# A change to a kernel

A Trainium2 kernel in raw Bass. Each change is traced through the code before it is run; then its result is given, and at the end why.

## The inputs

From the reference program:

~~~python
kernel_name = 'mk_cond_resid_d4_seqx_r4_8ca259'
~~~

The reference program's inputs, by name, type and shape:

~~~text
x: float32 [64, 64, 512]
itok_B_0_3: int32 [64]
itok_B_0_6: int32 [64]
itok_B_0_7: int32 [64]
itok_B_1_198: int32 [64]
L0_cond_W_base: float32 [512, 512]
L0_cond_Wt: float32 [512, 512]
L0_cond_A: float32 [4, 16, 512]
L0_cond_B_w: float32 [4, 512, 16]
L0_cond_Wp: float32 [512, 512]
L0_cond_scaling: float32 [4]
L1_cond_W: float32 [512, 512]
L1_cond_A: float32 [8, 16, 512]
L1_cond_Bm: float32 [8, 512, 16]
L1_cond_scalings: float32 [8]
L2_cond_weights: float32 [8, 64, 64]
L3_cond_weights: float32 [200, 64, 64]
~~~

## The kernel

This version passes the check below. Parts that the changes do not touch are left out, as marked.

~~~python
from contextlib import ExitStack
import concourse.bass as bass
from concourse import mybir
ALU = mybir.AluOpType
ACT = mybir.ActivationFunctionType
F32 = mybir.dt.float32
F32R = mybir.dt.float32r
I32 = mybir.dt.int32
PART = 128
BATCH = 64
SEQ = 64
D = 512
RANK = 16
E0 = 4
E1 = 8
E2 = 8
E3 = 200
KC = D // PART
PAIRS = BATCH * SEQ // PART
QUAD = 4
QUADS = PAIRS // QUAD
R0 = E0 * RANK
R1 = E1 * RANK
EF = E0 * E1
ZR = 4 * RANK
def wait(eng, sem, value):
    if not isinstance(value, int) or value > 0:
        eng.wait_ge(sem, value)
def build(nc, x, e0_ids, e1_ids, e2_ids, e3_ids, w_base, w_t, a0, b0, w_p, s0, w1, a1, b1, s1, w2, w3, out):
    ctx = ExitStack()
    with ctx:
        def sb(name, shape, dt=F32, of=ctx):
            return of.enter_context(nc.sbuf_tensor(name, shape, dt))
        def sem(name):
            return ctx.enter_context(nc.semaphore(name))
        v_table = nc.dram_tensor("v_table", [R0 + R1, 2 * D], F32, kind="Internal").ap()
        ident = sb("ident", [PART, PART])
# ... lines 38 to 48 left out
        first = ExitStack()
# ... lines 50 to 54 left out
        wb_sb = sb("wb_sb", [PART, KC, D], of=second)
        wt_sb = sb("wt_sb", [PART, KC, D], of=second)
        second.close()
        u_sel = [sb(f"u_sel{n}", [PART, KC, 2, ZR // 2]) for n in range(2)]
        v_sel = [sb(f"v_sel{u}", [PART, 2, D], F32R) for u in range(QUAD)]
        third = ExitStack()
        wpT = sb("wpT", [PART, 2, KC, D], F32R, of=third)
        third.close()
        o_sb = sb("o_sb", [PART, QUAD, D])
        yy = [sb(f"yy{u}", [PART, KC, 2, PART], F32R) for u in range(QUAD)]
        wt = sb("wt", [PART, 2, KC, D], F32R)
        wb = sb("wb", [PART, 2, KC, D], F32R)
        g1 = sb("g1", [PART, 2, KC, D], F32R)
# ... lines 68 to 92 left out
        p_now = sb("p_now", [PART, QUAD, SEQ])
        w2_sel = sb("w2_sel", [PART, QUAD, SEQ])
        w3_now = sb("w3_now", [PART, QUAD, SEQ])
        x_raw = sb("x_raw", [PART, QUAD, D])
        z = sb("z", [PART, 2, PART], F32R)
        z_half = sb("z_half", [ZR, 2, SEQ])
        z_sum = sb("z_sum", [ZR, 2, SEQ])
        y_all = [sb(f"y_all{n}", [PART, KC, PART]) for n in range(2)]
        y_ps = ctx.enter_context(nc.psum_tensor("y_ps", [PART, 2, D], F32))
        o_ps = [ctx.enter_context(nc.psum_tensor(f"o_ps{n}", [PART, D], F32)) for n in range(2)]
        z_ps = ctx.enter_context(nc.psum_tensor("z_ps", [PART, D], F32))
        p_ps = ctx.enter_context(nc.psum_tensor("p_ps", [PART, D], F32))
        spare_ps = [ctx.enter_context(nc.psum_tensor(f"spare_ps{n}", [PART, D], F32)) for n in range(2)]
        bank = [y_ps[:, 0, :], p_ps[:, :], y_ps[:, 1, :], spare_ps[0][:, :],
                o_ps[0][:, :], o_ps[1][:, :], z_ps[:, :], spare_ps[1][:, :]]
        ones_set = sem("ones_set")
        ident_set = sem("ident_set")
        ident2_set = sem("ident2_set")
# ... lines 111 to 122 left out
        w3_plus = sem("w3_plus")
        setup_ps = sem("setup_ps")
        setup_act = sem("setup_act")
        setup_dve = sem("setup_dve")
# ... lines 127 to 130 left out
        x_in = [sem(f"x_in{h}") for h in range(2)]
        y_done, yh_set, yl_set = sem("y_done"), sem("yh_set"), sem("yl_set")
        z_halved, z_summed = sem("z_halved"), sem("z_summed")
        yf_set = sem("yf_set")
        u_placed = sem("u_placed")
        z_done, zh_set, zl_set = sem("z_done"), sem("zh_set"), sem("zl_set")
        v_in = [sem(f"v_in{u}") for u in range(QUAD)]
        v_twice = sem("v_twice")
        o_done, o_set = sem("o_done"), sem("o_set")
# ... lines 140 to 143 left out
        ORDER = {"g1_0": 0, "g1_1": 1, "g1_2": 2, "g1_3": 3, "wpT_0": 0, "wpT_1": 1, "wpT_2": 2, "wpT_3": 3,
                 "a1T": 0, "w2T": 1, "a0T": 2, "v0": 3, "v0T": 0, "v1": 1, "gu1T": 2, "cross": 3,
                 "v0g1": 0, "u0T": 1, "gu1": 0, "u0": 3, "up_0": 0, "up_1": 3, "up_2": 2, "up_3": 1,
                 "g01_0": 6, "g01_1": 4, "g01_2": 5, "g01_3": 7}
        ACT_STEPS = ["g1_0", "wb_high_0", "g1_1", "wb_high_1", "g1_2", "g1_3", "b0_high", "wb_high_2", "wb_high_3",
                     "wpT_0", "wpT_1", "wpT_2", "wpT_3", "a1T", "a0T", "wt_high", "v0", "v0T", "v1", "v1_high",
                     "gu1T", "cross_high", "v0g1", "u0T", "gu1", "u0",
                     "g01_0", "g01_1", "g01_2", "g01_3"]
        DVE_STEPS = ["g1_0", "wb_low_0", "g1_1", "wb_low_1", "g1_2", "g1_3", "b0_low", "wb_low_2", "wb_low_3",
# ... lines 153 to 156 left out
        ACT_DONE = {name: n + 1 for n, name in enumerate(ACT_STEPS)}
        DVE_DONE = {name: n + 1 for n, name in enumerate(DVE_STEPS)}
        place = {name: n for n, name in enumerate(ORDER)}
        def y_of(u):
            return y_ps[:, :, D // 2 * (u % 2):D // 2 * (u % 2) + D // 2].rearrange("p b (k t) -> p b k t", k=KC)
        def z_of(rows):
            return z_ps[rows, 0:2 * SEQ].rearrange("p (n t) -> p n t", n=2)
        def next_half(i, h):
            return i + (h + 1) // 2, (h + 1) % 2
        def bank_of(name):
            return bank[ORDER[name]]
        block = ctx.enter_context(nc.Block())
        @block.sync
        def _(sp):
# ... lines 171 to 173 left out
            def load_wb(k):
                sp.dma_start(wb_sb[:, k, :], wb_rows[:, k, :]).then_inc(wb_in[k], 16)
# ... lines 176 to 190 left out
            def load(i, h):
                wait(sp, y_done, QUAD * (i - 1) + 2 * h + 2)
                sp.dma_start(x_raw[:, 2 * h:2 * h + 2, :],
                             x_rows[:, bass.ds(QUAD * i + 2 * h, 2), :]).then_inc(x_in[h], 16)
            def store_last(u):
                sp.wait_ge(o_set, QUAD * (QUADS - 1) + u + 1)
                sp.dma_start(out_rows[:, PAIRS - QUAD + u, :], o_sb[:, u, :]).then_inc(o_out[u // 2], 16)
            def store(i, h):
                sp.wait_ge(o_set, QUAD * i + 2 * h + 2)
                sp.dma_start(out_rows[:, bass.ds(QUAD * i + 2 * h, 2), :],
                             o_sb[:, 2 * h:2 * h + 2, :]).then_inc(o_out[h], 16)
            for h in range(2):
                load(0, h)
            def fetch_v(i, u):
                wait(sp, o_done, QUAD * (i - 1) + u + 1)
                code = sp.value_load(ef_code[0:1, bass.ds(QUAD * i + u, 1)], min_val=0, max_val=(E0 * E1) ** 2 - 1)
                for b in range(2):
                    e = (code >> (5 * b)) & (E0 - 1)
                    f = (code >> (5 * b + 2)) & (E1 - 1)
                    for part, row in ((0, e * RANK), (1, f * RANK + R0)):
                        to = 32 * b + 16 * part
                        sp.dma_start(v_sel[u][to:to + RANK, :, :].rearrange("p h d -> p (h d)").bitcast(F32),
                                     v_table[bass.ds(row, RANK), :]).then_inc(v_in[u], 16)
            sp.wait_ge(setup_dve, DVE_DONE["v1_low"])
            sp.dma_start(v_table[R0:, :],
                         v1_parts[:, :, :].rearrange("p h d -> p (h d)").bitcast(F32)).then_inc(table_out, 16)
            sp.wait_ge(setup_dve, DVE_DONE["v0g1"])
            sp.dma_start(v_table[0:R0, :],
                         v0g1_parts[:, :, :].rearrange("p h d -> p (h d)").bitcast(F32)).then_inc(table_out, 16)
            sp.wait_ge(table_out, 32)
            sp.wait_ge(zero_set, 1 + QUAD)
            sp.wait_ge(code_set, 1)
            for u in range(QUAD):
                fetch_v(0, u)
            def half(i, h, loads=True):
                if loads:
                    load(i + 1 + h, 1 - h)
                for u in range(2 * h, 2 * h + 2):
                    fetch_v(i + 1, u)
                store(i, h)
            load(1, 0)
            for h in range(2):
                half(0, h)
            with sp.Fori(1, QUADS - 2) as i:
                for h in range(2):
                    half(i, h)
            for h in range(2):
                half(QUADS - 2, h, h == 0)
            for u in range(QUAD):
                store_last(u)
            for h in range(2):
                sp.wait_ge(o_out[h], 16 * (QUADS - 1) + 32)
        @block.gpsimd
        def _(pool):
            nc.gpsimd.memset(ident[:, :], 0.0).then_inc(ones_set, 1)
            nc.gpsimd.iota(lane[:, :], pattern=[[0, PAIRS]], base=0, channel_multiplier=1).then_inc(iota_set, 1)
            nc.gpsimd.memset(owner[:, :], 1.0).then_inc(ones_set, 1)
# ... lines 248 to 255 left out
            def gather_w3(pairs):
                for j in pairs:
                    pool.indirect_dma_start(
                        out=w3_all[:, j, :], out_offset=None, in_=w3_flat,
                        in_offset=bass.IndirectOffsetOnAxis(ap=w3_rows[:, j:j + 1], axis=0)
                    ).then_inc(w3_in[min(j // QUAD, 2)], 16)
            def place_u(i, u):
                code = pool.value_load(ef_code[0:1, bass.ds(QUAD * i + u, 1)], min_val=0, max_val=(E0 * E1) ** 2 - 1)
                for b in range(2):
                    for part, e in ((0, (code >> (5 * b)) & (E0 - 1)), (1, ((code >> (5 * b)) & (EF - 1)) + E0)):
                        nc.gpsimd.tensor_copy(
                            u_sel[u % 2][:, :, b, RANK * part:RANK * part + RANK],
                            u_tab[:, :, bass.ds(e, 1), :].rearrange("p k a r -> p k (a r)")
                        ).then_inc(u_placed, 1)
            def plus_wb(k):
                pool.wait_ge(wb_in[k], 16)
                blk = wb_sb[:, k, PART * k:PART * k + PART]
                nc.gpsimd.tensor_tensor(blk, blk, ident[:, :], ALU.add).then_inc(wb_plus, 1)
            for c in range(KC):
                pool.wait_ge(w1_in[c], 16)
                blk = w1_sb[:, c, PART * c:PART * c + PART]
                nc.gpsimd.tensor_tensor(blk, blk, ident[:, :], ALU.add).then_inc(w1_plus, 1)
# ... lines 278 to 287 left out
            gather_w3(range(QUAD, 2 * QUAD))
            pool.wait_ge(wt_split, 1)
            pool.wait_ge(setup_dve, DVE_DONE["wb_low_3"])
            for t in v_sel:
                nc.gpsimd.memset(t[:, 1, :].bitcast(F32), 0.0).then_inc(zero_set, 1)
            pool.wait_ge(code_set, 1)
            pool.wait_ge(setup_act, ACT_DONE["u0"])
            pool.wait_ge(setup_dve, DVE_DONE["up_3"])
            for u in range(2):
                place_u(0, u)
            for i in range(QUADS):
                for h in range(2):
                    to, part = next_half(i, h)
                    if to < QUADS:
                        pool.wait_ge(z_done, 2 * i + h + 1)
                        for u in range(2 * part, 2 * part + 2):
                            place_u(to, u)
                    if h == 0 and i < QUADS - 2:
                        pool.wait_ge(w3_plus, i + 2)
                        gather_w3(range(QUAD * (i + 2), QUAD * (i + 3)))
        @block.scalar
        def _(act):
            def read(name, dst, src):
                act.wait_ge(setup_ps, place[name] + 1)
                nc.scalar.activation(dst, src, ACT.Copy).then_inc(setup_act, 1)
            def high(dst, src):
                nc.scalar.activation(dst, src, ACT.Copy).then_inc(setup_act, 1)
            sc = nc.scalar
            sc.dma_start(s0_sb[:, :], s0.partition_broadcast(PART)).then_inc(b0_in, 16)
# ... lines 317 to 319 left out
            def high_wb(k):
                act.wait_ge(wb_plus, k + 1)
                high(wb[:, 0, k, :], wb_sb[:, k, :])
            def read_g1(k):
                read(f"g1_{k}", g1[:, 0, k, :], bank_of(f"g1_{k}"))
# ... lines 325 to 346 left out
            read("gu1T", gu1T[:, :], bank_of("gu1T"))
            act.wait_ge(setup_dve, DVE_DONE["cross"])
            high(cross[:, 0, :], cross_all[:, :, :, :].rearrange("p f e r -> p (f e r)"))
            read("v0g1", v0g1_parts[:, 0, :], bank_of("v0g1")[0:R0, :])
            read("u0T", u0T[0:R0, :], bank_of("u0T")[0:R0, :])
            read("gu1", gu1[:, :, :, :].rearrange("p k f r -> p (k f r)"), bank_of("gu1"))
            def high_y(i, u):
                act.wait_ge(yf_set, QUAD * i + u + 1)
                wait(act, o_done, QUAD * (i - 1) + u + 1)
                nc.scalar.activation(yy[u][:, :, 0, :], y_all[u % 2][:, :, :], ACT.Copy).then_inc(yh_set, 1)
            def copy_p(i):
                act.wait_ge(p_done, 2 * QUAD * (i + 1))
                wait(act, y_done, QUAD * i)
                nc.scalar.activation(p_now[:, :, :], p_ps[:, 0:QUAD * SEQ].rearrange("p (n d) -> p n d", d=SEQ),
                                     ACT.Copy).then_inc(p_set, 1)
            def double_v(i, u):
                act.wait_ge(v_in[u], 64 * (i + 1))
                wait(act, o_done, QUAD * (i - 1) + u + 1)
                nc.scalar.activation(v_sel[u][ZR:, 0, :], v_sel[u][0:ZR, 0, :].bitcast(F32),
                                     ACT.Copy).then_inc(v_twice, 1)
            def copy_out(i, u):
                act.wait_ge(o_done, QUAD * i + u + 1)
                wait(act, o_out[u // 2], 16 * i)
                nc.scalar.activation(o_sb[:, u, :], o_ps[u % 2][:, :], ACT.Copy).then_inc(o_set, 1)
            def half(i, h, last=False):
                to, part = next_half(i, h)
                more = not (last and h == 1)
                act.wait_ge(z_done, 2 * i + h + 1)
                wait(act, z_summed, 2 * i + h)
                nc.scalar.activation(z_half[:, :, :], z_of(slice(ZR, PART)), ACT.Copy).then_inc(z_halved, 1)
                act.wait_ge(z_summed, 2 * i + h + 1)
                wait(act, o_done, QUAD * i + 2 * h)
                for b in range(2):
                    rows, toks = slice(ZR // 2 * b, ZR // 2 * b + ZR // 2), slice(SEQ * b, SEQ * b + SEQ)
                    nc.scalar.activation(z[rows, :, toks], z_sum[rows, :, :], ACT.Copy).then_inc(zh_set, 1)
                if more:
                    for u in range(2 * part, 2 * part + 2):
                        high_y(to, u)
                if h == 0 and not last:
                    copy_p(i + 1)
                copy_out(i, 2 * h)
                if more:
                    for u in range(2 * part, 2 * part + 2):
                        double_v(to, u)
                copy_out(i, 2 * h + 1)
            read("u0", u_tab[:, :, 0:E0, :].rearrange("p k e r -> p k (e r)"),
                 bank_of("u0")[:, 0:KC * R0].rearrange("p (k r) -> p k r", k=KC))
            act.wait_ge(zero_set, 1)
            copy_p(0)
            for t in range(KC):
                read(f"g01_{t}", g01[:, 0, t, :], bank_of(f"g01_{t}"))
            act.wait_ge(zero_set, 1 + QUAD)
            for u in range(2):
                high_y(0, u)
            for u in range(2):
                double_v(0, u)
            for h in range(2):
                half(0, h)
            with act.Fori(1, QUADS - 1) as i:
                for h in range(2):
                    half(i, h)
            for h in range(2):
                half(QUADS - 1, h, last=True)
        @block.vector
        def _(dve):
            def link(ins):
                steps[0] += 1
                ins.then_inc(code_step, 1)
                dve.wait_ge(code_step, steps[0])
            steps = [0]
            def find_w3_rows():
# ... lines 418 to 428 left out
            def scale(n, b_in, b_sb, b_by, s_sb):
                dve.wait_ge(b_in, 32)
                nc.vector.tensor_tensor(b_by[:, :, :, :].rearrange("p s e r -> p e s r"), b_sb[:, :, :, :],
                                        s_sb[:, :].unsqueeze(2).unsqueeze(3).to_broadcast([PART, n, KC, RANK]),
                                        ALU.mult).then_inc(b_scaled, 1)
            def read(name, dst, src, in1, op):
                dve.wait_ge(setup_ps, place[name] + 1)
                nc.vector.tensor_tensor(dst, src, in1, op).then_inc(setup_dve, 1)
            def low(dst, src, high, ready):
                dve.wait_ge(setup_act, ACT_DONE[ready])
                nc.vector.tensor_tensor(dst, src, high.bitcast(F32), ALU.subtract).then_inc(setup_dve, 1)
            def read_low(name, dst, src, high):
                dve.wait_ge(setup_act, ACT_DONE[name])
                read(name, dst, src, high.bitcast(F32), ALU.subtract)
            def low_wb(k):
                low(wb[:, 1, k, :], wb_sb[:, k, :], wb[:, 0, k, :], f"wb_high_{k}")
            def low_g1(k):
                read_low(f"g1_{k}", g1[:, 1, k, :], bank_of(f"g1_{k}"), g1[:, 0, k, :])
# ... lines 447 to 490 left out
            low(v1_parts[:, 1, :], v1[:, :], v1_parts[:, 0, :], "v1_high")
            dve.wait_ge(ident2_set, 5)
            read("cross", cross_all[:, :, :, :],
                 bank_of("cross")[:, 0:R1].rearrange("p (f r) -> p f r", r=RANK)
                 .unsqueeze(2).to_broadcast([PART, E1, E0, RANK]),
                 owner0[:, :].unsqueeze(1).unsqueeze(3).to_broadcast([PART, E1, E0, RANK]), ALU.mult)
            low(cross[:, 1, :], cross_all[:, :, :, :].rearrange("p f e r -> p (f e r)"), cross[:, 0, :], "cross_high")
            def copy_y(i, u):
                dve.wait_ge(y_done, QUAD * i + u // 2 * 2 + 2)
                wait(dve, z_done, 2 * i + u // 2)
                wait(dve, yh_set, QUAD * i + u - 1)
                nc.vector.tensor_copy(y_all[u % 2][:, :, :].rearrange("p k (b t) -> p b k t", b=2),
                                      y_of(u)).then_inc(yf_set, 1)
            def low_y(i, u):
                dve.wait_ge(yh_set, QUAD * i + u + 1)
                wait(dve, o_done, QUAD * (i - 1) + u + 1)
                nc.vector.tensor_tensor(yy[u][:, :, 1, :], y_all[u % 2][:, :, :],
                                        yy[u][:, :, 0, :].bitcast(F32), ALU.subtract).then_inc(yl_set, 1)
            def sum_z(i, h):
                dve.wait_ge(z_halved, 2 * i + h + 1)
                wait(dve, zh_set, 2 * (2 * i + h))
                nc.vector.tensor_tensor(z_sum[:, :, :], z_of(slice(0, ZR)), z_half[:, :, :],
                                        ALU.add).then_inc(z_summed, 1)
            def low_z(i, h):
                dve.wait_ge(zh_set, 2 * (2 * i + h + 1))
                for b in range(2):
                    rows, toks = slice(ZR // 2 * b, ZR // 2 * b + ZR // 2), slice(SEQ * b, SEQ * b + SEQ)
                    nc.vector.tensor_tensor(z[ZR + ZR // 2 * b:ZR + ZR // 2 * (b + 1), :, toks], z_sum[rows, :, :],
                                            z[rows, :, toks].bitcast(F32), ALU.subtract).then_inc(zl_set, 1)
            def add_w3(i):
                if isinstance(i, int) and i < 2:
                    dve.wait_ge(w3_in[i], 16 * QUAD)
                else:
                    dve.wait_ge(w3_in[2], 16 * QUAD * (i - 1))
                wait(dve, p_done, 2 * QUAD * i)
                nc.vector.tensor_tensor(w3_now[:, :, :], w3_all[:, bass.ds(QUAD * i, QUAD), :], ident2[:, :].unsqueeze(1).to_broadcast([PART, QUAD, SEQ]),
                                        ALU.add).then_inc(w3_plus, 1)
            def load_g(i):
                return dve.value_load(g_code[0:1, bass.ds(i, 1)], min_val=0, max_val=E2 ** (2 * QUAD) - 1)
            def place_w2(i):
                wait(dve, p_done, 2 * QUAD * i)
                code = load_g(i)
                for u in range(QUAD):
                    for b in range(2):
                        g = (code >> (3 * (2 * u + b))) & (E2 - 1)
                        rows = slice(SEQ * b, SEQ * b + SEQ)
                        nc.vector.tensor_copy(w2_sel[rows, u, :],
                                              w2T[rows, bass.ds(g, 1), :].rearrange("p a c -> p (a c)")
                                              ).then_inc(w2_placed, 1)
            def half(i, h, ahead=True, more=True):
                to, part = next_half(i, h)
                sum_z(i, h)
                low_z(i, h)
                if more:
                    for u in range(2 * part, 2 * part + 2):
                        copy_y(to, u)
                    for u in range(2 * part, 2 * part + 2):
                        low_y(to, u)
                if h == 1 and ahead:
                    add_w3(i + 2)
                    place_w2(i + 2)
            add_w3(0)
            dve.wait_ge(setup_dve, DVE_DONE["w2T"])
            dve.wait_ge(code_set, 1)
            place_w2(0)
            read_low("v0g1", v0g1_parts[:, 1, :], bank_of("v0g1")[0:R0, :], v0g1_parts[:, 0, :])
            read_low("u0T", u0T[R0:, :], bank_of("u0T")[0:R0, :], u0T[0:R0, :])
            dve.wait_ge(setup_act, ACT_DONE["gu1"])
            for k in range(KC):
                read(f"up_{k}", u_tab[:, k, E0:, :].rearrange("p (f e) r -> p f e r", f=E1),
                     bank_of(f"up_{k}").rearrange("p (f e r) -> p f e r", f=E1, e=E0),
                     gu1[:, k, :, :].unsqueeze(2).to_broadcast([PART, E1, E0, RANK]), ALU.add)
            for t in range(KC):
                read_low(f"g01_{t}", g01[:, 1, t, :], bank_of(f"g01_{t}"), g01[:, 0, t, :])
            for u in range(2):
                copy_y(0, u)
            for u in range(2):
                low_y(0, u)
            sum_z(0, 0)
            low_z(0, 0)
            add_w3(1)
            place_w2(1)
            for u in range(2, QUAD):
                copy_y(0, u)
            for u in range(2, QUAD):
                low_y(0, u)
            half(0, 1)
            with dve.Fori(1, QUADS - 2) as i:
                for h in range(2):
                    half(i, h)
            for h in range(2):
                half(QUADS - 2, h, ahead=False)
            for h in range(2):
                half(QUADS - 1, h, ahead=False, more=h == 0)
        @block.tensor
        def _(pe):
            def free_bank(name):
                last = None
                for before in list(ORDER)[:place[name]]:
                    if ORDER[before] == ORDER[name]:
                        last = before
                if last in ACT_DONE:
                    pe.wait_ge(setup_act, ACT_DONE[last])
                if last in DVE_DONE:
                    pe.wait_ge(setup_dve, DVE_DONE[last])
            def mm(dst, lhsT, rhs, start, stop):
                return nc.tensor.matmul(dst, lhsT, rhs, start=start, stop=stop)
            def product(dst, lhsT, rhs, chunks=KC):
                for k in range(chunks):
                    for a, b in ((0, 0), (0, 1), (1, 0)):
                        last = mm(dst, lhsT(a, k), rhs(b, k), k == 0 and a == b == 0, k == chunks - 1 and a == 1)
                return last
            def flip(name, src, chunks, rows=PART):
                for k in range(chunks):
                    last = nc.tensor.transpose(bank_of(name)[:, rows * k:rows * k + rows],
                                               src[:, PART * k:PART * k + PART], ident[0:rows, 0:rows])
                last.then_inc(setup_ps, 1)
            def g01_step(k):
                pe.wait_ge(setup_dve, max(DVE_DONE[f"g1_{k}"], DVE_DONE[f"wb_low_{k}"]))
                for t in range(KC):
                    for a, b in ((0, 0), (0, 1), (1, 0)):
                        last = mm(bank_of(f"g01_{t}"), wb[:, a, k, PART * t:PART * t + PART], g1[:, b, k, :],
                                  k == 0 and a == b == 0, k == KC - 1 and a == 1)
                    if k == KC - 1:
                        last.then_inc(setup_ps, 1)
            def keep_warm(count):
                for _ in range(count):
                    nc.tensor.transpose(spare_ps[1][:, 0:PART], ident[:, :], ident[:, :])
            pe.wait_ge(ident_set, 1)
            keep_warm(16)
            for c in range(KC):
# ... lines 622 to 682 left out
            def token_ready(i):
                pe.wait_ge(w2_placed, 2 * QUAD * (i + 1))
                pe.wait_ge(w3_plus, i + 1)
                wait(pe, p_set, i)
            def token_mix(i):
                for u in range(QUAD):
                    for b in range(2):
                        rows = slice(SEQ * b, SEQ * b + SEQ)
                        mm(p_ps[rows, SEQ * u:SEQ * u + SEQ], w2_sel[rows, u, :], w3_now[rows, u, :],
                           True, True).then_inc(p_done, 1)
            def mix_ready(i, h):
                pe.wait_ge(x_in[h], 16 * (i + 1))
                pe.wait_ge(p_set, i + 1)
            def mix(h):
                for u in range(2 * h, 2 * h + 2):
                    for k in range(KC):
                        for half in range(2):
                            to = slice(SEQ * half, SEQ * half + SEQ)
                            col = D // 2 * (u % 2) + SEQ * k
                            d = PART * k + SEQ * half
                            for b in range(2):
                                rows = slice(SEQ * b, SEQ * b + SEQ)
                                last = mm(y_ps[to, b, col:col + SEQ], x_raw[rows, u, d:d + SEQ], p_now[rows, u, :],
                                          True, True)
                    last.then_inc(y_done, 1)
            def apply(i, u):
                n = u % 2
                wait(pe, o_set, QUAD * i + u - 1)
                pe.wait_ge(yl_set, QUAD * i + u + 1)
                for k in range(KC):
                    mm(o_ps[n][:, :], yy[u][:, k, 0, :], g01[:, 0, k, :], k == 0, False)
                    mm(o_ps[n][:, :], yy[u][:, k, 0, :], g01[:, 1, k, :], False, False)
                    mm(o_ps[n][:, :], yy[u][:, k, 1, :], g01[:, 0, k, :], False, False)
                pe.wait_ge(zl_set, 2 * (2 * i + u // 2 + 1))
                pe.wait_ge(v_twice, QUAD * i + u + 1)
                mm(o_ps[n][:, :], z[:, n, :], v_sel[u][:, 0, :], False, False)
                mm(o_ps[n][:, :], z[:, n, :], v_sel[u][:, 1, :], False, True).then_inc(o_done, 1)
            def half(i, h, first=False, last=False):
                to, part = next_half(i, h)
                more = not (last and h == 1)
                pe.wait_ge(yf_set, QUAD * i + 2 * h + 2)
                pe.wait_ge(u_placed, 4 * (QUAD * i + 2 * h + 2))
                if more:
                    mix_ready(to, part)
                if h == 0 and not first and not last:
                    token_ready(i + 1)
                wait(pe, z_summed, 2 * i + h)
                for n in range(2):
                    for k in range(KC // 2):
                        for s in range(2):
                            for b in range(2):
                                row = ZR * s + ZR // 2 * b
                                done = mm(z_ps[row:row + ZR // 2, SEQ * n:SEQ * n + SEQ], u_sel[n][:, 2 * k + s, b, :],
                                          y_all[n][:, 2 * k + s, SEQ * b:SEQ * b + SEQ], k == 0, k == KC // 2 - 1)
                done.then_inc(z_done, 1)
                if more:
                    mix(part)
                if h == 0 and not first and not last:
                    token_mix(i + 1)
                apply(i, 2 * h)
                if h == 0 and first:
                    token_ready(1)
                    token_mix(1)
                apply(i, 2 * h + 1)
            free_bank("gu1")
            pe.wait_ge(setup_act, ACT_DONE["gu1T"])
            flip("gu1", gu1T, KC)
            free_bank("u0")
            pe.wait_ge(setup_dve, DVE_DONE["u0T"])
            pe.wait_ge(ident2_set, 5)
            for k in range(KC):
# ... lines 754 to 756 left out
            for k in range(KC):
                free_bank(f"up_{k}")
                for b in range(2):
                    last = mm(bank_of(f"up_{k}"), u0T[:, PART * k:PART * k + PART], cross[:, b, :], b == 0, b == 1)
                last.then_inc(setup_ps, 1)
            g01_step(2)
            pe.wait_ge(setup_dve, DVE_DONE["up_3"])
            token_ready(0)
            token_mix(0)
            g01_step(3)
            mix_ready(0, 0)
            mix(0)
            pe.wait_ge(setup_dve, DVE_DONE["g01_3"])
            for h in range(2):
                half(0, h, first=True)
            with pe.Fori(1, QUADS - 1) as i:
                for h in range(2):
                    half(i, h)
            for h in range(2):
                half(QUADS - 1, h, last=True)
_INS = ['x', 'itok_B_0_3', 'itok_B_0_6', 'itok_B_0_7', 'itok_B_1_198',
        'L0_cond_W_base', 'L0_cond_Wt', 'L0_cond_A', 'L0_cond_B_w', 'L0_cond_Wp', 'L0_cond_scaling',
        'L1_cond_W', 'L1_cond_A', 'L1_cond_Bm', 'L1_cond_scalings', 'L2_cond_weights', 'L3_cond_weights']
def kernel(**inputs):
# ... lines 781 to 786 left out
    for name in _INS:
        a = _np.ascontiguousarray(inputs[name])
        arrays[f"in_{name}_dram"] = a
        args.append(nc.dram_tensor(f"in_{name}_dram", a.shape, _mybir.dt.from_np(a.dtype), kind="ExternalInput").ap())
    args.append(nc.dram_tensor("out_dram", (BATCH, SEQ, D), F32, kind="ExternalOutput").ap())
# ... lines 792 to 795 left out
~~~

## The check

Each version is built for the chip and then run in the instruction-level simulator with its race detector on. The run must end, and the outputs must be finite and agree with the reference within bounds. A version can fail by a data race, a semaphore race, a deadlock, NaN or inf, wrong values, a read of memory that it has not written, or a refusal by the build. The simulator fills memory that was never written with NaN and refuses most reads of bytes that still belong to an earlier tile.

## Change 1, to the kernel above

~~~diff
--- before.py
+++ after.py
@@ -55,7 +55,7 @@
         wb_sb = sb("wb_sb", [PART, KC, D], of=second)
         wt_sb = sb("wt_sb", [PART, KC, D], of=second)
         second.close()
-        u_sel = [sb(f"u_sel{n}", [PART, KC, 2, ZR // 2]) for n in range(2)]
+        u_sel = [sb(f"u_sel{u}", [PART, KC, 2, ZR // 2]) for u in range(QUAD)]
         v_sel = [sb(f"v_sel{u}", [PART, 2, D], F32R) for u in range(QUAD)]
         third = ExitStack()
         wpT = sb("wpT", [PART, 2, KC, D], F32R, of=third)
@@ -94,17 +94,16 @@
         w2_sel = sb("w2_sel", [PART, QUAD, SEQ])
         w3_now = sb("w3_now", [PART, QUAD, SEQ])
         x_raw = sb("x_raw", [PART, QUAD, D])
-        z = sb("z", [PART, 2, PART], F32R)
-        z_half = sb("z_half", [ZR, 2, SEQ])
-        z_sum = sb("z_sum", [ZR, 2, SEQ])
-        y_all = [sb(f"y_all{n}", [PART, KC, PART]) for n in range(2)]
-        y_ps = ctx.enter_context(nc.psum_tensor("y_ps", [PART, 2, D], F32))
+        z = sb("z", [PART, QUAD, PART], F32R)
+        z_half = sb("z_half", [ZR, QUAD, SEQ])
+        z_sum = sb("z_sum", [ZR, QUAD, SEQ])
+        y_all = [sb(f"y_all{u}", [PART, KC, PART]) for u in range(QUAD)]
+        y_ps = ctx.enter_context(nc.psum_tensor("y_ps", [PART, QUAD, D], F32))
         o_ps = [ctx.enter_context(nc.psum_tensor(f"o_ps{n}", [PART, D], F32)) for n in range(2)]
         z_ps = ctx.enter_context(nc.psum_tensor("z_ps", [PART, D], F32))
         p_ps = ctx.enter_context(nc.psum_tensor("p_ps", [PART, D], F32))
-        spare_ps = [ctx.enter_context(nc.psum_tensor(f"spare_ps{n}", [PART, D], F32)) for n in range(2)]
-        bank = [y_ps[:, 0, :], p_ps[:, :], y_ps[:, 1, :], spare_ps[0][:, :],
-                o_ps[0][:, :], o_ps[1][:, :], z_ps[:, :], spare_ps[1][:, :]]
+        bank = [y_ps[:, 0, :], p_ps[:, :], y_ps[:, 1, :], y_ps[:, 2, :],
+                o_ps[0][:, :], o_ps[1][:, :], z_ps[:, :], y_ps[:, 3, :]]
         ones_set = sem("ones_set")
         ident_set = sem("ident_set")
         ident2_set = sem("ident2_set")
@@ -158,11 +157,9 @@
         DVE_DONE = {name: n + 1 for n, name in enumerate(DVE_STEPS)}
         place = {name: n for n, name in enumerate(ORDER)}
         def y_of(u):
-            return y_ps[:, :, D // 2 * (u % 2):D // 2 * (u % 2) + D // 2].rearrange("p b (k t) -> p b k t", k=KC)
+            return y_ps[:, u // 2 * 2:u // 2 * 2 + 2, D // 2 * (u % 2):D // 2 * (u % 2) + D // 2].rearrange("p b (k t) -> p b k t", k=KC)
         def z_of(rows):
-            return z_ps[rows, 0:2 * SEQ].rearrange("p (n t) -> p n t", n=2)
-        def next_half(i, h):
-            return i + (h + 1) // 2, (h + 1) % 2
+            return z_ps[rows, 0:QUAD * SEQ].rearrange("p (n t) -> p n t", n=QUAD)
         def bank_of(name):
             return bank[ORDER[name]]
         block = ctx.enter_context(nc.Block())
@@ -222,20 +219,20 @@
             sp.wait_ge(code_set, 1)
             for u in range(QUAD):
                 fetch_v(0, u)
-            def half(i, h, loads=True):
+            def turn(i, loads=True):
                 if loads:
-                    load(i + 1 + h, 1 - h)
-                for u in range(2 * h, 2 * h + 2):
-                    fetch_v(i + 1, u)
-                store(i, h)
-            load(1, 0)
+                    for h in range(2):
+                        load(i + 2, h)
+                for h in range(2):
+                    for u in range(2 * h, 2 * h + 2):
+                        fetch_v(i + 1, u)
+                    store(i, h)
             for h in range(2):
-                half(0, h)
+                load(1, h)
+            turn(0)
             with sp.Fori(1, QUADS - 2) as i:
-                for h in range(2):
-                    half(i, h)
-            for h in range(2):
-                half(QUADS - 2, h, h == 0)
+                turn(i)
+            turn(QUADS - 2, loads=False)
             for u in range(QUAD):
                 store_last(u)
             for h in range(2):
@@ -264,7 +261,7 @@
                 for b in range(2):
                     for part, e in ((0, (code >> (5 * b)) & (E0 - 1)), (1, ((code >> (5 * b)) & (EF - 1)) + E0)):
                         nc.gpsimd.tensor_copy(
-                            u_sel[u % 2][:, :, b, RANK * part:RANK * part + RANK],
+                            u_sel[u][:, :, b, RANK * part:RANK * part + RANK],
                             u_tab[:, :, bass.ds(e, 1), :].rearrange("p k a r -> p k (a r)")
                         ).then_inc(u_placed, 1)
             def plus_wb(k):
@@ -293,18 +290,16 @@
             pool.wait_ge(code_set, 1)
             pool.wait_ge(setup_act, ACT_DONE["u0"])
             pool.wait_ge(setup_dve, DVE_DONE["up_3"])
-            for u in range(2):
+            for u in range(QUAD):
                 place_u(0, u)
-            for i in range(QUADS):
-                for h in range(2):
-                    to, part = next_half(i, h)
-                    if to < QUADS:
-                        pool.wait_ge(z_done, 2 * i + h + 1)
-                        for u in range(2 * part, 2 * part + 2):
-                            place_u(to, u)
-                    if h == 0 and i < QUADS - 2:
-                        pool.wait_ge(w3_plus, i + 2)
-                        gather_w3(range(QUAD * (i + 2), QUAD * (i + 3)))
+            gather_w3(range(2 * QUAD, 3 * QUAD))
+            for i in range(QUADS - 1):
+                if i < QUADS - 3:
+                    pool.wait_ge(w3_plus, i + 3)
+                    gather_w3(range(QUAD * (i + 3), QUAD * (i + 4)))
+                pool.wait_ge(z_done, i + 1)
+                for u in range(QUAD):
+                    place_u(i + 1, u)
         @block.scalar
         def _(act):
             def read(name, dst, src):
@@ -353,7 +348,7 @@
             def high_y(i, u):
                 act.wait_ge(yf_set, QUAD * i + u + 1)
                 wait(act, o_done, QUAD * (i - 1) + u + 1)
-                nc.scalar.activation(yy[u][:, :, 0, :], y_all[u % 2][:, :, :], ACT.Copy).then_inc(yh_set, 1)
+                nc.scalar.activation(yy[u][:, :, 0, :], y_all[u][:, :, :], ACT.Copy).then_inc(yh_set, 1)
             def copy_p(i):
                 act.wait_ge(p_done, 2 * QUAD * (i + 1))
                 wait(act, y_done, QUAD * i)
@@ -368,27 +363,31 @@
                 act.wait_ge(o_done, QUAD * i + u + 1)
                 wait(act, o_out[u // 2], 16 * i)
                 nc.scalar.activation(o_sb[:, u, :], o_ps[u % 2][:, :], ACT.Copy).then_inc(o_set, 1)
-            def half(i, h, last=False):
-                to, part = next_half(i, h)
-                more = not (last and h == 1)
-                act.wait_ge(z_done, 2 * i + h + 1)
-                wait(act, z_summed, 2 * i + h)
+            def turn(i, first=False, ahead=True, more=True):
+                act.wait_ge(z_done, i + 1)
+                wait(act, z_summed, i)
                 nc.scalar.activation(z_half[:, :, :], z_of(slice(ZR, PART)), ACT.Copy).then_inc(z_halved, 1)
-                act.wait_ge(z_summed, 2 * i + h + 1)
-                wait(act, o_done, QUAD * i + 2 * h)
+                act.wait_ge(z_summed, i + 1)
+                wait(act, o_done, QUAD * i)
                 for b in range(2):
                     rows, toks = slice(ZR // 2 * b, ZR // 2 * b + ZR // 2), slice(SEQ * b, SEQ * b + SEQ)
                     nc.scalar.activation(z[rows, :, toks], z_sum[rows, :, :], ACT.Copy).then_inc(zh_set, 1)
-                if more:
-                    for u in range(2 * part, 2 * part + 2):
-                        high_y(to, u)
-                if h == 0 and not last:
-                    copy_p(i + 1)
-                copy_out(i, 2 * h)
-                if more:
-                    for u in range(2 * part, 2 * part + 2):
-                        double_v(to, u)
-                copy_out(i, 2 * h + 1)
+                if ahead and not first:
+                    copy_p(i + 2)
+                for u in range(2):
+                    double_v(i, u)
+                for u in range(QUAD):
+                    copy_out(i, u)
+                    if first and u == 1:
+                        copy_p(1)
+                    if u < 2:
+                        double_v(i, u + 2)
+                    if more and not first:
+                        high_y(i + 1, u)
+                if first:
+                    for u in range(QUAD):
+                        high_y(1, u)
+                    copy_p(2)
             read("u0", u_tab[:, :, 0:E0, :].rearrange("p k e r -> p k (e r)"),
                  bank_of("u0")[:, 0:KC * R0].rearrange("p (k r) -> p k r", k=KC))
             act.wait_ge(zero_set, 1)
@@ -396,17 +395,13 @@
             for t in range(KC):
                 read(f"g01_{t}", g01[:, 0, t, :], bank_of(f"g01_{t}"))
             act.wait_ge(zero_set, 1 + QUAD)
-            for u in range(2):
+            for u in range(QUAD):
                 high_y(0, u)
-            for u in range(2):
-                double_v(0, u)
-            for h in range(2):
-                half(0, h)
-            with act.Fori(1, QUADS - 1) as i:
-                for h in range(2):
-                    half(i, h)
-            for h in range(2):
-                half(QUADS - 1, h, last=True)
+            turn(0, first=True)
+            with act.Fori(1, QUADS - 2) as i:
+                turn(i)
+            turn(QUADS - 2, ahead=False)
+            turn(QUADS - 1, ahead=False, more=False)
         @block.vector
         def _(dve):
             def link(ins):
@@ -497,22 +492,22 @@
             low(cross[:, 1, :], cross_all[:, :, :, :].rearrange("p f e r -> p (f e r)"), cross[:, 0, :], "cross_high")
             def copy_y(i, u):
                 dve.wait_ge(y_done, QUAD * i + u // 2 * 2 + 2)
-                wait(dve, z_done, 2 * i + u // 2)
-                wait(dve, yh_set, QUAD * i + u - 1)
-                nc.vector.tensor_copy(y_all[u % 2][:, :, :].rearrange("p k (b t) -> p b k t", b=2),
+                wait(dve, z_done, i)
+                wait(dve, yh_set, QUAD * (i - 1) + u + 1)
+                nc.vector.tensor_copy(y_all[u][:, :, :].rearrange("p k (b t) -> p b k t", b=2),
                                       y_of(u)).then_inc(yf_set, 1)
             def low_y(i, u):
                 dve.wait_ge(yh_set, QUAD * i + u + 1)
                 wait(dve, o_done, QUAD * (i - 1) + u + 1)
-                nc.vector.tensor_tensor(yy[u][:, :, 1, :], y_all[u % 2][:, :, :],
+                nc.vector.tensor_tensor(yy[u][:, :, 1, :], y_all[u][:, :, :],
                                         yy[u][:, :, 0, :].bitcast(F32), ALU.subtract).then_inc(yl_set, 1)
-            def sum_z(i, h):
-                dve.wait_ge(z_halved, 2 * i + h + 1)
-                wait(dve, zh_set, 2 * (2 * i + h))
+            def sum_z(i):
+                dve.wait_ge(z_halved, i + 1)
+                wait(dve, zh_set, 2 * i)
                 nc.vector.tensor_tensor(z_sum[:, :, :], z_of(slice(0, ZR)), z_half[:, :, :],
                                         ALU.add).then_inc(z_summed, 1)
-            def low_z(i, h):
-                dve.wait_ge(zh_set, 2 * (2 * i + h + 1))
+            def low_z(i):
+                dve.wait_ge(zh_set, 2 * (i + 1))
                 for b in range(2):
                     rows, toks = slice(ZR // 2 * b, ZR // 2 * b + ZR // 2), slice(SEQ * b, SEQ * b + SEQ)
                     nc.vector.tensor_tensor(z[ZR + ZR // 2 * b:ZR + ZR // 2 * (b + 1), :, toks], z_sum[rows, :, :],
@@ -537,18 +532,19 @@
                         nc.vector.tensor_copy(w2_sel[rows, u, :],
                                               w2T[rows, bass.ds(g, 1), :].rearrange("p a c -> p (a c)")
                                               ).then_inc(w2_placed, 1)
-            def half(i, h, ahead=True, more=True):
-                to, part = next_half(i, h)
-                sum_z(i, h)
-                low_z(i, h)
+            def turn(i, ahead=True, more=True):
+                sum_z(i)
+                low_z(i)
                 if more:
-                    for u in range(2 * part, 2 * part + 2):
-                        copy_y(to, u)
-                    for u in range(2 * part, 2 * part + 2):
-                        low_y(to, u)
-                if h == 1 and ahead:
-                    add_w3(i + 2)
-                    place_w2(i + 2)
+                    for u in range(QUAD):
+                        copy_y(i + 1, u)
+                    low_y(i + 1, 0)
+                if ahead:
+                    place_w2(i + 3)
+                    add_w3(i + 3)
+                if more:
+                    for u in range(1, QUAD):
+                        low_y(i + 1, u)
             add_w3(0)
             dve.wait_ge(setup_dve, DVE_DONE["w2T"])
             dve.wait_ge(code_set, 1)
@@ -562,26 +558,28 @@
                      gu1[:, k, :, :].unsqueeze(2).to_broadcast([PART, E1, E0, RANK]), ALU.add)
             for t in range(KC):
                 read_low(f"g01_{t}", g01[:, 1, t, :], bank_of(f"g01_{t}"), g01[:, 0, t, :])
-            for u in range(2):
+            for u in range(QUAD):
                 copy_y(0, u)
             for u in range(2):
                 low_y(0, u)
-            sum_z(0, 0)
-            low_z(0, 0)
-            add_w3(1)
-            place_w2(1)
-            for u in range(2, QUAD):
-                copy_y(0, u)
+            sum_z(0)
+            low_z(0)
             for u in range(2, QUAD):
                 low_y(0, u)
-            half(0, 1)
-            with dve.Fori(1, QUADS - 2) as i:
-                for h in range(2):
-                    half(i, h)
-            for h in range(2):
-                half(QUADS - 2, h, ahead=False)
-            for h in range(2):
-                half(QUADS - 1, h, ahead=False, more=h == 0)
+            for i in range(1, 3):
+                add_w3(i)
+                place_w2(i)
+            for u in range(QUAD):
+                copy_y(1, u)
+            for u in range(QUAD):
+                low_y(1, u)
+            add_w3(3)
+            place_w2(3)
+            with dve.Fori(1, QUADS - 3) as i:
+                turn(i)
+            turn(QUADS - 3, ahead=False)
+            turn(QUADS - 2, ahead=False)
+            turn(QUADS - 1, ahead=False, more=False)
         @block.tensor
         def _(pe):
             def free_bank(name):
@@ -615,7 +613,7 @@
                         last.then_inc(setup_ps, 1)
             def keep_warm(count):
                 for _ in range(count):
-                    nc.tensor.transpose(spare_ps[1][:, 0:PART], ident[:, :], ident[:, :])
+                    nc.tensor.transpose(y_ps[:, 3, 0:PART], ident[:, :], ident[:, :])
             pe.wait_ge(ident_set, 1)
             keep_warm(16)
             for c in range(KC):
@@ -690,11 +688,12 @@
                         rows = slice(SEQ * b, SEQ * b + SEQ)
                         mm(p_ps[rows, SEQ * u:SEQ * u + SEQ], w2_sel[rows, u, :], w3_now[rows, u, :],
                            True, True).then_inc(p_done, 1)
-            def mix_ready(i, h):
-                pe.wait_ge(x_in[h], 16 * (i + 1))
+            def mix_ready(i):
+                for h in range(2):
+                    pe.wait_ge(x_in[h], 16 * (i + 1))
                 pe.wait_ge(p_set, i + 1)
-            def mix(h):
-                for u in range(2 * h, 2 * h + 2):
+            def mix():
+                for u in range(QUAD):
                     for k in range(KC):
                         for half in range(2):
                             to = slice(SEQ * half, SEQ * half + SEQ)
@@ -702,7 +701,7 @@
                             d = PART * k + SEQ * half
                             for b in range(2):
                                 rows = slice(SEQ * b, SEQ * b + SEQ)
-                                last = mm(y_ps[to, b, col:col + SEQ], x_raw[rows, u, d:d + SEQ], p_now[rows, u, :],
+                                last = mm(y_ps[to, u // 2 * 2 + b, col:col + SEQ], x_raw[rows, u, d:d + SEQ], p_now[rows, u, :],
                                           True, True)
                     last.then_inc(y_done, 1)
             def apply(i, u):
@@ -713,37 +712,34 @@
                     mm(o_ps[n][:, :], yy[u][:, k, 0, :], g01[:, 0, k, :], k == 0, False)
                     mm(o_ps[n][:, :], yy[u][:, k, 0, :], g01[:, 1, k, :], False, False)
                     mm(o_ps[n][:, :], yy[u][:, k, 1, :], g01[:, 0, k, :], False, False)
-                pe.wait_ge(zl_set, 2 * (2 * i + u // 2 + 1))
+                pe.wait_ge(zl_set, 2 * (i + 1))
                 pe.wait_ge(v_twice, QUAD * i + u + 1)
-                mm(o_ps[n][:, :], z[:, n, :], v_sel[u][:, 0, :], False, False)
-                mm(o_ps[n][:, :], z[:, n, :], v_sel[u][:, 1, :], False, True).then_inc(o_done, 1)
-            def half(i, h, first=False, last=False):
-                to, part = next_half(i, h)
-                more = not (last and h == 1)
-                pe.wait_ge(yf_set, QUAD * i + 2 * h + 2)
-                pe.wait_ge(u_placed, 4 * (QUAD * i + 2 * h + 2))
-                if more:
-                    mix_ready(to, part)
-                if h == 0 and not first and not last:
-                    token_ready(i + 1)
-                wait(pe, z_summed, 2 * i + h)
-                for n in range(2):
+                mm(o_ps[n][:, :], z[:, u, :], v_sel[u][:, 0, :], False, False)
+                mm(o_ps[n][:, :], z[:, u, :], v_sel[u][:, 1, :], False, True).then_inc(o_done, 1)
+            def reduce(i):
+                pe.wait_ge(yf_set, QUAD * (i + 1))
+                pe.wait_ge(u_placed, 4 * QUAD * (i + 1))
+                wait(pe, z_summed, i)
+                for u in range(QUAD):
                     for k in range(KC // 2):
                         for s in range(2):
                             for b in range(2):
                                 row = ZR * s + ZR // 2 * b
-                                done = mm(z_ps[row:row + ZR // 2, SEQ * n:SEQ * n + SEQ], u_sel[n][:, 2 * k + s, b, :],
-                                          y_all[n][:, 2 * k + s, SEQ * b:SEQ * b + SEQ], k == 0, k == KC // 2 - 1)
+                                done = mm(z_ps[row:row + ZR // 2, SEQ * u:SEQ * u + SEQ], u_sel[u][:, 2 * k + s, b, :],
+                                          y_all[u][:, 2 * k + s, SEQ * b:SEQ * b + SEQ], k == 0, k == KC // 2 - 1)
                 done.then_inc(z_done, 1)
+            def turn(i, ahead=True, more=True):
                 if more:
-                    mix(part)
-                if h == 0 and not first and not last:
-                    token_mix(i + 1)
-                apply(i, 2 * h)
-                if h == 0 and first:
-                    token_ready(1)
-                    token_mix(1)
-                apply(i, 2 * h + 1)
+                    mix_ready(i + 1)
+                if ahead:
+                    token_ready(i + 2)
+                reduce(i)
+                if more:
+                    mix()
+                if ahead:
+                    token_mix(i + 2)
+                for u in range(QUAD):
+                    apply(i, u)
             free_bank("gu1")
             pe.wait_ge(setup_act, ACT_DONE["gu1T"])
             flip("gu1", gu1T, KC)
@@ -764,16 +760,24 @@
             token_ready(0)
             token_mix(0)
             g01_step(3)
-            mix_ready(0, 0)
-            mix(0)
+            mix_ready(0)
+            mix()
             pe.wait_ge(setup_dve, DVE_DONE["g01_3"])
-            for h in range(2):
-                half(0, h, first=True)
-            with pe.Fori(1, QUADS - 1) as i:
-                for h in range(2):
-                    half(i, h)
-            for h in range(2):
-                half(QUADS - 1, h, last=True)
+            reduce(0)
+            for u in range(2):
+                apply(0, u)
+            token_ready(1)
+            token_mix(1)
+            apply(0, 2)
+            mix_ready(1)
+            mix()
+            token_ready(2)
+            token_mix(2)
+            apply(0, QUAD - 1)
+            with pe.Fori(1, QUADS - 2) as i:
+                turn(i)
+            turn(QUADS - 2, ahead=False)
+            turn(QUADS - 1, ahead=False, more=False)
 _INS = ['x', 'itok_B_0_3', 'itok_B_0_6', 'itok_B_0_7', 'itok_B_1_198',
         'L0_cond_W_base', 'L0_cond_Wt', 'L0_cond_A', 'L0_cond_B_w', 'L0_cond_Wp', 'L0_cond_scaling',
         'L1_cond_W', 'L1_cond_A', 'L1_cond_Bm', 'L1_cond_scalings', 'L2_cond_weights', 'L3_cond_weights']
~~~

### Trace

1. The hunks in order.
   - `u_sel` goes from 2 to 4 buffers.
   - `z`, `z_half`, `z_sum` widen from 2 to `QUAD` groups, and `y_all` goes to 4 buffers.
   - `y_ps` goes from 2 banks to 4. `spare_ps` is removed. `bank[3]` becomes `y_ps[:, 2, :]` and `bank[7]` becomes `y_ps[:, 3, :]`.
   - `y_of` and `z_of` are re-indexed, and `next_half` goes.
   - SP: `half` becomes `turn`, with loads two quads ahead.
   - Pool: `place_u` uses `u_sel[u]`, and `gather_w3` runs three quads ahead.
   - ACT: `turn` replaces `half`; `copy_p`, `double_v` and `high_y` are reordered.
   - DVE: `copy_y`, `sum_z`, `low_z` and `turn` are re-counted, `low_y` uses `y_all[u]`, and `add_w3`/`place_w2` run three ahead.
   - PE: `keep_warm` targets `y_ps[:, 3, 0:PART]`; `mix` covers four pairs; `reduce` and `turn` are new, as are the prologue and loop.

2. PSUM space. `y_ps` takes 4 banks (4 x 512 fp32), `o_ps` 2, `z_ps` 1 and `p_ps` 1, which is 8 banks of 2 KiB. That exactly fills the 8 banks. Each matmul output stays in one bank: `col` reaches at most 256+192, plus 64 = 512.

3. SBUF growth. `u_sel` adds 2 KiB, `z` 1 KiB, `z_half` and `z_sum` 0.5 KiB each, `y_all` 4 KiB: 8 KiB per partition. The total cannot be formed because lines 38 to 48, 50 to 54 and 68 to 92 are left out. The larger `u_sel` shifts `v_sel` over the closed `second` region. The `v_sel` memsets still sit behind `wt_split` and `wb_low_3`, and `place_u` behind `setup_dve >= up_3`. The printed lines show no new exposure there.

4. Shapes. `z_of` reads columns 0:256 as 4 groups of 64. `reduce` writes `SEQ * u`, up to 256, so the range is fully written. `z_half[:, :, :]` is [64, 4, 64], which matches. `z[rows, :, toks]` is [32, 4, 64] against `z_sum[rows]`, also a match. `apply` reads `z[:, u, :]`, whose upper rows come from `low_z`. Each z group's `start` lands in the same bank in turn, and an earlier u is complete by then, so clearing its bits changes no data.

5. Bank aliasing in setup: who still holds `y_ps` banks 2 and 3 when the first `mix()` runs? `ORDER` is unchanged. Index 3 holds `w2T`, `v0`, `cross`, `u0`, `up_1`; index 7 holds only `g01_3`. For index 3, PE runs `pe.wait_ge(setup_dve, DVE_DONE["up_3"])` before `token_ready(0)`, and `up_3` follows `up_1` on DVE. `y_ps[:, 2, :]` is therefore free. Banks 0 and 2 of the list (`y_ps` 0 and 1) have `up_0` and `up_2` as last users, covered by the same wait.

6. Index 7. `g01_step(3)` writes `bank_of("g01_3")` = `bank[7]` = `y_ps[:, 3, :]`, and its last matmul increments `setup_ps`. The readers are ACT `read("g01_3", g01[:, 0, 3, :], ...)` and DVE `read_low("g01_3", ...)`, which itself waits for ACT's step. The PE lines after it are:
   `g01_step(3)`
   `mix_ready(0)`
   `mix()`
   `pe.wait_ge(setup_dve, DVE_DONE["g01_3"])`.
   The wait that frees the bank stands after `mix()`. The new `mix()` with u = 2 and b = 1 writes `y_ps[to, 2 // 2 * 2 + 1, ...]` = `y_ps[to, 3, 0:64]` and onward; u = 3 fills columns 256:512. Together they overwrite the whole bank on both partition halves.

7. Does `mix_ready(0)` give the order instead? It waits for `x_in[0] >= 16`, `x_in[1] >= 16` and `p_set >= 1`. `load(0, h)` has no effective wait for i = 0, since `QUAD * (-1) + 2 * h + 2` is at most 0. `p_set` reaches 1 at `copy_p(0)`, which ACT issues before its `read(f"g01_{t}")` loop. Neither increment follows the `g01_3` reads. `token_ready(0)` waits for `w2_placed >= 8` and `w3_plus >= 1`, both set by DVE long before the g01 reads.

8. Does PE timing hide it? After `g01_step(3)`, PE issues 16 small matmuls per pair, so 32 of them before bank 3 is touched. On the other side, ACT must do four 512-column copies, each near 0.6 µs by the Trainium skill on ScalarE, and DVE a subtraction after each. The g01 group increments arrive only within `g01_step(3)`. The PE writes therefore very likely land before or during the reads of `g01_3`, and no semaphore orders them on any schedule. In the old code `mix(0)` wrote only `y_ps` banks 0 and 1 while `g01_3` lay in `spare_ps[1]`, so the late wait was enough there. The Trainium skill's PSUM page also makes a TensorE write beside a ScalarE or VectorE access in the same bank and quadrant a collision.

9. `keep_warm` on `y_ps[:, 3, 0:PART]`: its printed call precedes every g01 use. Later calls may lie in lines 622 to 682, which are left out, but the target is the same logical bank 7 as before.

10. Steady deadlock check, prologue. PE `reduce(0)` needs `yf_set` 4 (`copy_y(0, 0..3)`, with `y_done` 4 met by `mix()`) and `u_placed` 16. `apply(0, 0)` needs `yl_set` 1, `zl_set` 2 and `v_twice` 1, all supplied. `token_mix(1)` needs `w2_placed` 16 and `w3_plus` 2; DVE supplies these after `low_z(0)` with `p_done >= 8`. `add_w3(2)` needs `p_done` 16, from `token_mix(1)`, and `w3_in[2]` 64. `apply(0, 2)` needs `o_set` 1. `mix_ready(1)` needs `p_set` 2, from ACT `copy_p(1)` after `copy_out(0, 1)`. The chain advances.

11. Middle trip i = 1. PE needs `x_in` 48 (`load(2, h)` after `y_done` 6 and 8), `p_set` 3 (`copy_p(2)`), `w3_plus` 4, `w2_placed` 32 and `u_placed` 32, where Pool places after `z_done` 1. `add_w3(3)` needs `w3_in[2]` 128; Pool gathers 12..15 after `w3_plus` 3. No cycle appears. Reuse of `y_ps` is covered by `reduce`'s `yf_set` wait before `mix()`, and reuse of `u_sel` by `z_done`.

12. Last trips. With `QUADS` 8, PE turn 5 is the last with `ahead`, and its `token_mix(7)` uses `add_w3(7)` from DVE turn 4. ACT `copy_p(7)` is in turn 5. Pool gathers quad 7 at i = 4. Counts agree, so the run would finish.

13. Weighing. The certain fault is in the prologue: the first four-pair `mix()` writes `y_ps[:, 3, :]` while ACT and DVE still have unordered reads of `g01_3` there. Corrupted `g01` values would follow, but the race detector should meet the unordered PSUM access first. Forecast: a data race.

Verdict before the run: it fails with a data race (chance of passing: 3 in 100).

### Result

The version failed with a data race.

~~~text
PsumBankConflict: PSUM bank conflict (core 0): PE WRITE(y_ps) and the earlier Activation READ(y_ps) both use PSUM bank 3, partitions 0-31, and nothing orders them: the earlier instruction is Activation instruction #36 and engine PE is only synchronized with Activation instructions through #32.
Prior Instruction I-2921 : ACT Activation wait:S[setup_ps]>=28 out=[dt.float32r@g01_set+1536:[[4096, 128], [1, 512]]] in=[dt.float32@y_ps_set+1536:[[2048, 128], [1, 512]], 0, 1, 0] func=ActivationFunctionType.Copy  update:S[setup_act]++1
Current Instruction I-4308 :  PE Matmult out=[dt.float32@y_ps_set+1536:[[2048, 64], [1, 64]]] in=[dt.float32@p_now_set+16512:[[256, 64], [1, 64]], dt.float32@x_raw_set+132096:[[2048, 64], [1, 64]]] start_tensor_calc=True stop_tensor_calc=True tile_size=(64, 64) tile_position=(64, 0) 
~~~

## Trying a fix

Step 6 found this fault. I-4308 is the u = 2, b = 1 matmul of the prologue `mix()`, in bank 3. Activation instruction #36, I-2921, is `read("g01_3", ...)`. PE is synchronized only through #32, because its `g01_3` wait follows `mix()`.

~~~diff
--- before.py
+++ after.py
@@ -762,6 +762,6 @@
             g01_step(3)
             mix_ready(0)
+            pe.wait_ge(setup_dve, DVE_DONE["g01_3"])
             mix()
-            pe.wait_ge(setup_dve, DVE_DONE["g01_3"])
             reduce(0)
             for u in range(2):
~~~

The DVE step `g01_3` follows the matching ACT read, so its wait now orders both readers before `mix()` writes bank 3. No cycle arises: those reads need `token_mix(0)` and `g01_step(3)`, both issued earlier on PE, and nothing from `mix()`. No count or size changes. The printed later trips balance; the remaining risk is a fault this one hid, above all in the shifted SBUF layout with its left-out lines. Chance of passing: 88 in 100.

The patched version passed the check.

The run confirms that moving `pe.wait_ge(setup_dve, DVE_DONE["g01_3"])` before `mix()` orders the bank and causes no deadlock; the patched version was not run on a chip. It cures the fault. It gives up the overlap of the first `mix()` with the g01 reads, also for pairs 0 and 1, which write only `y_ps` banks 0 and 1. A wait between pairs 1 and 2 would also serve, but no run tested it.

## Why change 1 failed

The deciding rule is in the message and the Trainium skill's PSUM page: a TensorE write beside a ScalarE or VectorE read of one bank and quadrant must be ordered. Before the change, `mix(0)` wrote two other banks, so the late wait sufficed. A chip would be exposed to `PSUM_COLLISION` and to mixing results read as g01 (not run).

The trace in hindsight. Steps 6 and 7 decided it. Two steps are false in detail. Step 5 says "Index 3 holds `w2T`"; `ORDER` gives w2T index 1, and index 3 also holds g1_3 and wpT_3. Step 8 says "32 of them before bank 3 is touched"; 33 come first, since u = 2 starts with b = 0 in `y_ps` bank 2. Neither changes the finding. Step 8's timing estimate was not needed, because the checker objects to missing order. Step 9 rested partly on left-out lines for later `keep_warm` calls. The patched version leaves the semaphore counts of steps 10 to 12 in place, and it ran to the end.

To carry over. When separate PSUM scratch banks are folded into a widened working tensor, check for each setup product in those banks that the first working write to the bank, in the prologue too, is ordered after the product's last ACT and DVE read, by a wait that stands before that write, directly or through a chain of semaphores.
